# A change to a kernel

A Trainium2 kernel in raw Bass. Each change is traced through the code before it is run; then its result is given, and at the end why.

## The inputs

From the reference program:

~~~python
kernel_name = 'mk_lm_tower_d2_tok_ids512_r4_5a3b27'
~~~

The reference program's inputs, by name, type and shape:

~~~text
x: int32 [1, 2048]
L0_tok_conv_w: float32 [128, 8000, 3]
L0_attn_g: float32 [128]
L0_attn_W1: float32 [128, 128]
L0_attn_b1: float32 [128]
L0_attn_W2: float32 [128, 128]
L0_attn_b2: float32 [128]
L0_attn_dw_w: float32 [128, 128, 9]
L0_attn_dw_b: float32 [128]
L0_attn_pw_w: float32 [128, 128, 1]
L0_attn_pw_b: float32 [128]
L0_attn_Wi: float32 [128, 128]
L0_attn_bi: float32 [128]
L0_attn_Wr: float32 [128, 128]
L0_attn_br: float32 [128]
L0_attn_lam: float32 [128]
L0_attn_Wm1: float32 [128, 512]
L0_attn_bm1: float32 [512]
L0_attn_Wm2: float32 [512, 128]
L0_attn_bm2: float32 [128]
L0_ffn_Wg: float32 [128, 8]
L0_ffn_W1: float32 [8, 128, 128]
L0_ffn_b1: float32 [8, 128]
L0_ffn_W2: float32 [8, 128, 128]
L0_ffn_b2: float32 [8, 128]
L0_ffn_gamma: float32 [8, 128]
L0_ffn_beta: float32 [8, 128]
L1_attn_A: float32 [64, 64]
L1_attn_Bm: float32 [64, 128]
L1_attn_Cm: float32 [128, 64]
L1_attn_Dm: float32 [128, 128]
L1_attn_Wi: float32 [128, 128]
L1_attn_bi: float32 [128]
L1_attn_Wo: float32 [128, 128]
L1_attn_bo: float32 [128]
L1_attn_gamma: float32 [128]
L1_attn_beta: float32 [128]
L1_ffn_gate_w: float32 [16, 128]
L1_ffn_re_w1: float32 [16, 128, 512]
L1_ffn_re_b1: float32 [16, 512]
L1_ffn_re_w2: float32 [16, 512, 128]
L1_ffn_re_b2: float32 [16, 128]
L1_ffn_se_w1: float32 [2, 128, 512]
L1_ffn_se_b1: float32 [2, 512]
L1_ffn_se_w2: float32 [2, 512, 128]
L1_ffn_se_b2: float32 [2, 128]
~~~

## The kernel

This version passes the check below. Parts that the changes do not touch are left out, as marked.

~~~python
from contextlib import ExitStack
import concourse.bass as bass
from concourse import mybir
F32 = mybir.dt.float32
I32 = mybir.dt.int32
BF16 = mybir.dt.bfloat16
U32 = mybir.dt.uint32
ALU = mybir.AluOpType
ACT = mybir.ActivationFunctionType
AX = mybir.AxisListType
P = 128
T = 2048
NT = T // P
GT = 4
NG = NT // GT
GC = GT * P
TAPS0 = 3
K = 9
HALO = K // 2
MULT = 4
E0 = 8
E1 = 16
TOP1 = 4
SHARED = 2
ES = E1 + SHARED
FC = 4
NS = 64
LN_EPS = 1e-5
RMS_EPS = 1e-6
SQD = float(P) ** 0.5
SCAN_LEVELS = 7
POW_LEVELS = 4 + SCAN_LEVELS - 1
COLS = ["g", "b1", "b2", "dw_b", "pw_b", "bi", "br", "lam", "bm1_0", "bm1_1", "bm1_2", "bm1_3",
        "gamma", "beta"] + [f"moe_b1_{e}" for e in range(E0)]
ROW_BM2, ROW_BI, ROW_BO, ROW_B2, ROW_GAMMA = 0, 1, 2, 3, 3 + E0
ROWS = 3 + 2 * E0
FH = FC * P
XRING = 8
BODY = 2 * XRING
NACC = 2
RT = -(-(T * TOP1 // P + E1 - 1) // XRING) * XRING
LEAD = 2
GLEAD = 5
R_COMB = P
RW = P + E1
class BankQueue:
    def __init__(self, nc, ctx, name, banks, keys):
        self.banks = banks
        self.at = {key: n for n, key in enumerate(keys)}
        assert len(self.at) == len(keys)
        self.filled = ctx.enter_context(nc.semaphore(f"{name}_filled"))
        self.emptied = ctx.enter_context(nc.semaphore(f"{name}_emptied"))
        self.issued = 0
    def fill(self, pe, key):
        n = self.at[key]
        assert n == self.issued, (key, n, self.issued)
        self.issued += 1
        if n >= 2:
            pe.wait_ge(self.emptied, n - 1)
        return self.banks[n % 2]
    def full(self, eng, key):
        n = self.at[key]
        eng.wait_ge(self.filled, n + 1)
        return self.banks[n % 2]
    def taken(self, eng, key):
        eng.wait_ge(self.emptied, self.at[key] + 1)
def lm_tower_kernel(nc, ids, table, consts, cols, rows, attn_w, dw_w, wm1, wm2, moe_wg, moe_w1, moe_w2,
                    moe_beta, ssm_a, ssm_bT, ssm_c, ssm_d, ssm_wiT, ssm_woT, gate_wT, ffn_w1, ffn_w2, ffn_b1, ffn_b2,
                    consts_bf, slot_consts, rows_dram, sums_dram, out):
    with ExitStack() as ctx:
        def sb(name, shape, dt=F32):
            return ctx.enter_context(nc.sbuf_tensor(f"sb_{name}", shape, dt))
        def sem(name):
            return ctx.enter_context(nc.semaphore(name))
        ident = sb("ident", [P, P])
        iota = sb("iota", [P, E1])
        col = sb("col", [P, len(COLS)])
        row = sb("row", [P, ROWS * P])
        w_attn = sb("w_attn", [P, 5, P])
        w_conv = sb("w_conv", [P, K, P])
        b_conv = sb("b_conv", [P, 1])
        w_m1 = sb("w_m1", [P, MULT * P])
        w_m2 = sb("w_m2", [P, MULT, P])
        w_g0 = sb("w_g0", [P, E0])
        w_e1 = sb("w_e1", [P, E0, P])
        w_e2 = sb("w_e2", [P, E0, P])
        w_beta = sb("w_beta", [E0, P])
        w_a = sb("w_a", [NS, 2 * NS])
        w_bT = sb("w_bT", [P, NS])
        w_c = sb("w_c", [P, NS])
# ... lines 91 to 99 left out
        ones = sb("ones", [P, P], BF16)
        numbers = sb("numbers", [P, NT + 1 + P + RT])
        id1, spare1 = numbers[:, 0:NT], numbers[:, NT:NT + 1]
        pos_no, tile_no = numbers[:, NT + 1:NT + 1 + P], numbers[:, NT + 1 + P:]
        def column(name):
            n = COLS.index(name)
            return col[:, n:n + 1]
        def spread_row(at, n=1):
            return row[:, at * P:(at + n) * P]
# ... lines 109 to 111 left out
        h = sb("h", [P, NT, P])
        skip = sb("skip", [P, NT, P])
        x_row = sb("x_row", [P, NT, RW])
        xn = x_row[:, :, 0:P]
        xT = sb("xT", [P, NT * P])
        lpad = sb("lpad", [P, T + 2 * HALO])
        early = sb("early", [P, 4, T])
        gl, lx, rg, ig = (early[:, n, :] for n in range(4))
        late = sb("late", [P, 2, T])
        ra, rb = (late[:, n, :] for n in range(2))
        w_dw = late[:, 0, 0:K * P].rearrange("p (k c) -> p k c", c=P)
        zc = sb("zc", [P, 2, GC])
# ... lines 124 to 159 left out
        slot = sb("slot", [P, TOP1, NT], I32)
        past = area_pow[0:1, 0:RT * E1].rearrange("p (t e) -> p t e", e=E1)
        expert_f = sb("expert_f", [1, RT])
        expert_of = sb("expert_of", [1, RT], I32)
        spos = sb("spos", [P, TOP1, NT])
        stile = sb("stile", [P, TOP1, NT])
        slot_bits = sb("slot_bits", [P, TOP1, NT], I32)
        pos_hot = skip[:].rearrange("p (n k) c -> p n k c", k=TOP1)
        tile_hot = lpad[:, 0:4 * TOP1 * RT].rearrange("p (n k c) -> p n k c", n=4, k=TOP1)
        list_f = sb("list_f", [P, RT])
        unused = sb("unused", [P, RT])
        slot_list = sb("slot_list", [P, RT], I32)
        ids_in = sb("ids_in", [P, XRING], I32)
        xin = area_q[:, 0:XRING * RW].rearrange("p (n c) -> p n c", c=RW)
        xinT = area_q[:, XRING * RW:XRING * RW + 2 * P].rearrange("p (n c) -> p n c", c=P)
        yout = area_q[:, XRING * RW + 2 * P:XRING * RW + (2 + NACC) * P].rearrange("p (n c) -> p n c", c=P)
        w1_in = zc
        hT = sq[:].rearrange("p n (f c) -> p n f c", c=P)
        pst = ctx.enter_context(nc.psum_tensor("pst", [P, 8, GC], F32))
        bank = [pst[:, b, :] for b in range(8)]
        G, I = range(NG), range(NT)
        tr = BankQueue(nc, ctx, "transposed", bank[0:2],
                       [("xT_a", g) for g in G] + [("xT_b", g) for g in G] + [("xT_c", g) for g in G]
                       + [("combT0", g) for g in G] + [("xT_d", g) for g in G] + [("uT", g) for g in G]
                       + [("xT_e", g) for g in G] + [("list",)] + [("combT1", g) for g in G])
        ma = BankQueue(nc, ctx, "for_act", bank[2:4],
                       [("l2", g) for g in G] + [(w, c) for c in G for w in ("r", "i")]
                       + [("hid0", g, e) for g in G for e in range(E0)]
                       + [("hid1", g, e, f) for g in G for e in range(SHARED) for f in range(FC)])
        def ssm_keys(lo, hi):
            keys = []
            for i in range(lo, hi):
                keys += [("q", i)] + ([("pow", i)] if i < POW_LEVELS else [])
            return keys
        mv_keys = [("woC",), ("woD",)] + ssm_keys(0, NT // 2) + [("taps", n) for n in range(3)]
        mv_keys += [("l1", g) for g in G] + [("lx", c) for c in G] + ssm_keys(NT // 2, NT)
        mv_keys += [("wm1", g, m) for g in G for m in range(MULT)]
        mv_keys += [("state", i) for i in I] + [("carry", k) for k in range(SCAN_LEVELS)]
        mq = BankQueue(nc, ctx, "for_dve", bank[4:6], mv_keys)
        tm_keys = [("pT", g) for g in G] + [("out0", g) for g in G] + [("logit0", g) for g in G]
        tm_keys += [("y0", i, half) for i in range(2) for half in range(2)] + [("beta0", g) for g in G]
        tm_keys += [("y0", i, half) for i in range(2, NT) for half in range(2)]
        tm_keys += [("hm", g) for g in G] + [("y_ssm", g) for g in G] + [("logit1", g) for g in G]
        tm_keys += [("y1", 0), ("rank",), ("y1", 1), ("y1", 2), ("y1", 3)]
        tm_keys += [("b2", g) for g in G]
        tm = BankQueue(nc, ctx, "token_major", bank[6:8], tm_keys)
        ld_const = sem("ld_const")
        ld_ids = sem("ld_ids")
        ld_ssm = sem("ld_ssm")
        ld_attn = sem("ld_attn")
        ld_moe = sem("ld_moe")
        ld_rows = sem("ld_rows")
        ld_shared = sem("ld_shared")
        ld_w1 = sem("ld_w1")
        ld_w2 = sem("ld_w2")
        gathered_in = [sem(f"gathered_in{n}") for n in range(XRING)]
        blank_ready = sem("blank_ready")
        blank_stored = sem("blank_stored")
        rows_ready = sem("rows_ready")
        rows_stored = sem("rows_stored")
        pos_ready = sem("pos_ready")
        pos_hot_ready = sem("pos_hot_ready")
        tile_hot_ready = sem("tile_hot_ready")
        list_done = sem("list_done")
        ids_ready = sem("ids_ready")
        chosen_ready = sem("chosen_ready")
        slot_ready = sem("slot_ready")
        rx_filled, rx_emptied = sem("rx_filled"), sem("rx_emptied")
        rt_filled, rt_emptied = sem("rt_filled"), sem("rt_emptied")
        ry_filled, ry_emptied = sem("ry_filled"), sem("ry_emptied")
        summed = [sem(f"summed{a}") for a in range(NACC)]
        ld_sum = [sem(f"ld_sum{a}") for a in range(NACC)]
        dma_started = sem("dma_started")
        hid1_used = sem("hid1_used")
        total_ready = sem("total_ready")
        emb = [sem(f"emb{g}") for g in G]
        gate0 = sem("gate0")
        dve_step = sem("dve_step")
        pool_step = sem("pool_step")
        var_ready = sem("var_ready")
        std_ready = sem("std_ready")
        x_ready = sem("x_ready")
        lam_dve = sem("lam_dve")
        lam_act = sem("lam_act")
        ix_ready = sem("ix_ready")
        decay_ready = sem("decay_ready")
        prod_ready = sem("prod_ready")
        x1_ready = sem("x1_ready")
        ssq_ready = sem("ssq_ready")
        base_ready = sem("base_ready")
        gelu_ready = sem("gelu_ready")
        centered = sem("centered")
        exp0_ready = sem("exp0_ready")
        gate0_dve = sem("gate0_dve")
        comb0_ready = sem("comb0_ready")
        sq0_ready = sem("sq0_ready")
        sd0_ready = sem("sd0_ready")
        v0_ready = sem("v0_ready")
        moe_ready = sem("moe_ready")
        hb_ready = sem("hb_ready")
        h2_base = sem("h2_base")
        exp1_dve = sem("exp1_dve")
        exp1_act = sem("exp1_act")
        comb1_ready = sem("comb1_ready")
        acc_ready = sem("acc_ready")
        out_done = sem("out_done")
        X_A, X_B, X_C, X_D, X_U, X_E = (NG * n for n in range(6))
        V_A, V_C, V_D, V_U, V_E = (NG * n for n in range(5))
        hid0 = work[:, 0:2 * E0 * GC].rearrange("p (s e c) -> p s e c", s=2, e=E0)
        hidm = work[:, 0:2 * MULT * GC].rearrange("p (s e c) -> p s e c", s=2, e=MULT)
        hid1 = late[:].rearrange("p s (e c) -> p s e c", e=FC)
        YR = 8
        def y_of(n):
            return early[:, 0:2, :].rearrange("p a (n c) -> p (a n) c", c=GC)[:, n % YR, :]
        def z_of(n):
            return early[:, 2:4, :].rearrange("p a (n c) -> p (a n) c", c=GC)[:, n % YR, :]
        w_e1_all = early[:].rearrange("p a c -> p (a c)")
        w_e2_all = work
        sum_in = [skip[:].rearrange("p i d -> p (i d)"), xT[:], lpad[:, 0:T], ra]
        def routed_steps(eng, step, lead=LEAD):
            full = (RT - GLEAD - 1) // BODY
            for u in range(-lead, BODY):
                step(u, 0)
            with eng.Fori(1, full) as body:
                k = body * (BODY // XRING)
                for u in range(BODY):
                    step(u, k)
            for u in range(BODY * full, RT):
                step(u, 0)
        block = ctx.enter_context(nc.Block())
        @block.sync
        def _(sp):
            sp.dma_start(tok[:], ids).then_inc(ld_ids, 16)
            for dst, src in ((w_a, ssm_a), (w_c, ssm_c), (w_d, ssm_d), (w_oT, ssm_woT), (w_bT, ssm_bT),
                             (w_iT, ssm_wiT)):
                sp.dma_start(dst[:], src).then_inc(ld_ssm, 16)
            sp.dma_start(ident[:], consts[:, 0:P]).then_inc(ld_const, 16)
            sp.dma_start(iota[:], consts[:, P:P + E1]).then_inc(ld_const, 16)
            sp.dma_start(col[:], cols).then_inc(ld_const, 16)
            sp.dma_start(numbers[:], slot_consts).then_inc(ld_const, 16)
            sp.dma_start(w_attn[:], attn_w).then_inc(ld_attn, 16)
            sp.dma_start(w_dw, dw_w).then_inc(ld_attn, 16)
            sp.dma_start(w_m1[:], wm1).then_inc(ld_attn, 16)
            sp.dma_start(w_m2[:], wm2).then_inc(ld_attn, 16)
            sp.dma_start(row[:], rows.partition_broadcast(P)).then_inc(ld_rows, 16)
            for dst, src in ((w_g0, moe_wg), (w_e1, moe_w1), (w_e2, moe_w2), (w_beta, moe_beta),
                             (w_g1, gate_wT), (w_b2, ffn_b2)):
                sp.dma_start(dst[:], src).then_inc(ld_moe, 16)
            for dst, src in ((b1T, ffn_b1), (tri, consts_bf[:, 0:P]), (ones, consts_bf[:, P:2 * P])):
                sp.dma_start(dst[:], src).then_inc(ld_shared, 16)
            sp.wait_ge(blank_ready, 1)
            sp.wait_ge(x_ready, NG)
            sp.dma_start(rows_dram[T:T + P, :], blank[:]).then_inc(blank_stored, 16)
            for a in range(NACC):
                sp.dma_start(sums_dram[a].rearrange("(n p) c -> p n c", p=P),
                             blank[:, 0:P].unsqueeze(1).to_broadcast([P, NT + 1, P])).then_inc(blank_stored, 16)
            sp.wait_ge(tm.filled, tm.at[("y0", NT - 1, 1)] + 1)
            sp.dma_start(w_sh1[:], ffn_w1[:, E1:ES, :]).then_inc(ld_shared, 16)
            sp.dma_start(w_sh2[:], ffn_w2[:, E1:ES, :]).then_inc(ld_shared, 16)
            sp.dma_start(w_e2_all[:], ffn_w2[:, 0:E1, :].rearrange("p e f -> p (e f)")).then_inc(ld_w2, 16)
            sp.wait_ge(moe_ready, NT)
            sp.dma_start(w_e1_all, ffn_w1[:, 0:E1, :].rearrange("p e f -> p (e f)")).then_inc(ld_w1, 16)
            sp.wait_ge(rows_ready, 1)
            sp.dma_start(rows_dram[0:T, :].rearrange("(p i) c -> p (i c)", i=NT),
                         x_row[:].rearrange("p i c -> p (i c)")).then_inc(rows_stored, 16)
            for a in range(NACC):
                sp.wait_ge(summed[a], 16 * (RT // NACC))
                if a == 0:
                    sp.wait_ge(ry_filled, RT)
                sp.dma_start(sum_in[a], sums_dram[a][0:T, :].rearrange("(p i) d -> p (i d)", i=NT)
                             ).then_inc(ld_sum[a], 16)
            sp.wait_ge(total_ready, 1)
            sp.dma_start(out[0].rearrange("(p i) d -> p i d", i=NT), h[:]).then_inc(out_done, 16)
            sp.wait_ge(out_done, 16)
        @block.gpsimd
        def _(pool):
            steps = [0]
            def link(ins):
                steps[0] += 1
                ins.then_inc(pool_step, 1)
                pool.wait_ge(pool_step, steps[0])
            nc.gpsimd.memset(blank[:], 0.0).then_inc(blank_ready, 1)
            link(nc.gpsimd.memset(gathered[:, NT + 1, :], 0.0))
            pool.wait_ge(ld_ids, 16)
            for j in range(NT + 2):
                n = P - 1 if j == NT + 1 else P
                g = max(0, min((j - 2) // GT, NG - 1))
                pool.indirect_dma_start(
                    out=gathered[0:n, j, :], out_offset=None, in_=table,
                    in_offset=bass.IndirectOffsetOnAxis(ap=tok[0:n, j:j + 1], axis=0)).then_inc(emb[g], 16)
            pool.wait_ge(ld_rows, 16)
            for g in G:
                s = slice(g * GT, (g + 1) * GT)
                pool.wait_ge(x1_ready, g + 1)
                link(nc.gpsimd.tensor_tensor(h[:, s, :], h[:, s, :], skip[:, s, :], ALU.add))
                nc.gpsimd.tensor_tensor(
                    h[:, s, :], h[:, s, :],
                    spread_row(ROW_BM2).unsqueeze(1).to_broadcast([P, GT, P]), ALU.add).then_inc(base_ready, 1)
            for n in range(2 * NT):
                tm.taken(pool, ("y0", n // 2, n % 2))
                if n >= YR:
                    pool.wait_ge(moe_ready, (n - YR) // 2 + 1)
                nc.gpsimd.tensor_tensor(z_of(n), y_of(n), spread_row(ROW_GAMMA + 4 * (n % 2), 4),
                                        ALU.mult).then_inc(v0_ready, 1)
            for g in G:
                s = slice(g * GT, (g + 1) * GT)
                pool.wait_ge(x_ready, X_D + g + 1)
                nc.gpsimd.tensor_tensor(
                    h[:, s, :], h[:, s, :],
                    spread_row(ROW_BO).unsqueeze(1).to_broadcast([P, GT, P]), ALU.add).then_inc(h2_base, 1)
            pool.wait_ge(pos_ready, 1)
            for i in I:
                if i >= 4:
                    pool.wait_ge(list_done, i - 3)
                for k in range(TOP1 // 2):
                    ins = nc.gpsimd.tensor_scalar(tile_hot[:, i % 4, k, :], tile_no, stile[:, k, i:i + 1],
                                                  id1[:, i:i + 1], ALU.is_equal, ALU.mult)
                ins.then_inc(tile_hot_ready, 1)
            pool.wait_ge(rows_stored, 16)
            pool.wait_ge(blank_stored, 16 * (1 + NACC))
            def gather_rows(n, k):
                pool.wait_ge(ids_ready, n + 1 + k * XRING)
                if n >= XRING or not isinstance(k, int):
                    pool.wait_ge(ry_emptied, n + 1 - XRING + k * XRING)
                pool.sem_inc(dma_started, 1)
                pool.indirect_dma_start(
                    out=xin[:, n % XRING, :], out_offset=None, in_=rows_dram,
                    in_offset=bass.IndirectOffsetOnAxis(ap=ids_in[:, n % XRING:n % XRING + 1], axis=0)
                    ).then_inc(gathered_in[n % XRING], 16)
            def add_rows(n, k):
                a = n % NACC
                pool.wait_ge(ry_emptied, n + 1 + k * XRING)
                if n >= NACC or not isinstance(k, int):
                    pool.wait_ge(summed[a], 16 * (n // NACC + k * (XRING // NACC)))
                pool.sem_inc(dma_started, 1)
                pool.indirect_dma_start(
                    out=sums_dram[a],
                    out_offset=bass.IndirectOffsetOnAxis(ap=ids_in[:, n % XRING:n % XRING + 1], axis=0),
                    in_=yout[:, a, :], in_offset=None, compute_op=ALU.add).then_inc(summed[a], 16)
            def step(s, k):
                if s + GLEAD < RT and s + GLEAD >= 0:
                    gather_rows(s + GLEAD, k)
                if s >= 0:
                    add_rows(s, k)
            routed_steps(pool, step, GLEAD)
        @block.scalar
        def _(act):
            def root(first, g):
                s = slice(g * GT, (g + 1) * GT)
                act.wait_ge(var_ready, first + g + 1)
                if first == V_A:
                    nc.scalar.activation(nrm[:, s], mv[:, s, 1], ACT.Sqrt, scale=float(P))
                nc.scalar.activation(std[:, s], mv[:, s, 1], ACT.Sqrt, bias=eps_ln).then_inc(std_ready, 1)
            def take_xT(key, g, scale=None, bias=None):
                src = tr.full(act, (key, g))
                dst = xT[:, g * GC:(g + 1) * GC]
                if scale is None:
                    nc.scalar.copy(dst, src).then_inc(tr.emptied, 1)
                elif bias is None:
                    nc.scalar.activation(dst, src, ACT.Copy, scale=scale).then_inc(tr.emptied, 1)
                else:
                    nc.scalar.activation(dst, src, ACT.Identity, scale=scale, bias=bias).then_inc(tr.emptied, 1)
            eps_ln = LN_EPS
# ... lines 423 to 436 left out
            for c in G:
                s = slice(c * GC, (c + 1) * GC)
                for key, dst, b in (("r", rg, "br"), ("i", ig, "bi")):
                    src = ma.full(act, (key, c))
                    nc.scalar.activation(dst[:, s], src, ACT.Sigmoid, bias=column(b)).then_inc(ma.emptied, 1)
                ma.taken(act, ("r", c))
                nc.scalar.activation(ra[:, s], rg[:, s], ACT.Exp, scale=lamv[:, 8:9]).then_inc(decay_ready, 1)
                nc.scalar.activation(rb[:, s], rg[:, s], ACT.Exp, scale=lamv[:, 9:10]).then_inc(decay_ready, 1)
                act.wait_ge(decay_ready, 3 * c + 2)
                nc.scalar.activation(rb[:, s], rb[:, s], ACT.Sqrt, scale=-1.0, bias=1.0).then_inc(decay_ready, 1)
            for g in G:
                act.wait_ge(x1_ready, g + 1)
                for i in range(g * GT, (g + 1) * GT):
                    last = nc.scalar.activation(sq[:, 0, (i % GT) * P:(i % GT + 1) * P], skip[:, i, :],
                                                ACT.Square, accum_out=nrm[:, i:i + 1])
                last.then_inc(ssq_ready, 1)
                act.wait_ge(ssq_ready, 2 * g + 1)
                s = slice(g * GT, (g + 1) * GT)
                nc.scalar.activation(std[:, s], nrm[:, s], ACT.Sqrt).then_inc(ssq_ready, 1)
            for g in G:
# ... lines 457 to 469 left out
            def hidden0(g, e):
                if g >= 2 and e == 0:
                    act.wait_ge(tm.filled, tm.at[("y0", (g - 1) * GT - 1, 1)] + 1)
                src = ma.full(act, ("hid0", g, e))
                nc.scalar.activation(hid0[:, g % 2, e, :], src, ACT.Relu,
                                     bias=column(f"moe_b1_{e}")).then_inc(ma.emptied, 1)
            def squares(i):
                for half in range(2):
                    tm.taken(act, ("y0", i, half))
                    y = y_of(2 * i + half)
                    for q in range(4):
                        e = 4 * half + q
                        ins = nc.scalar.activation(sq[:, half, q * P:(q + 1) * P], y[:, q * P:(q + 1) * P],
                                                   ACT.Square, accum_out=ss[:, i, e:e + 1])
                ins.then_inc(sq0_ready, 1)
                act.wait_ge(sq0_ready, i + 1)
                nc.scalar.activation(ss[:, i, :], ss[:, i, :], ACT.Sqrt, scale=1.0 / P,
                                     bias=eps_ln).then_inc(sd0_ready, 1)
# ... lines 488 to 514 left out
            def hidden1(g, e):
                n = g * SHARED + e
                if g and e < SHARED - 1:
                    act.wait_ge(hid1_used, g)
                elif g:
                    act.wait_ge(tm.filled, tm.at[("y1", g - 1)] + 1)
                for f in range(FC):
                    b = (E1 + e) * FC + f
                    src = ma.full(act, ("hid1", g, e, f))
                    nc.scalar.activation(hid1[:, n % 2, f, :], src, ACT.Gelu,
                                         bias=b1T[:, b:b + 1]).then_inc(ma.emptied, 1)
# ... lines 526 to 535 left out
            src = tr.full(act, ("list",))
            nc.scalar.copy(list_f[:], src[:, 0:RT]).then_inc(tr.emptied, 1)
            for g in G:
                src = tr.full(act, ("combT1", g))
                nc.scalar.copy(combT[:, g * GC:(g + 1) * GC], src[0:ES, :]).then_inc(tr.emptied, 1)
            act.wait_ge(slot_ready, 1)
            def step(s, k):
                n = s + 1
                if n < 0 or n >= RT:
                    return
                at = k * XRING + n
                act.wait_ge(rt_filled, at + 1)
                e = act.value_load(expert_of[0:1, bass.ds(at, 1)], min_val=0, max_val=E1 - 1)
                for f in range(FC):
                    ins = nc.scalar.activation(hT[:, n % 2, f, :], bank[4 + n % 2][:, f * P:(f + 1) * P],
                                               ACT.Gelu, bias=b1T[:, bass.ds(e * FC + f, 1)])
                ins.then_inc(rt_emptied, 1)
            routed_steps(act, step)
        @block.vector
        def _(dve):
            steps = [0]
            def mark(ins):
                steps[0] += 1
                ins.then_inc(dve_step, 1)
            def settle():
                dve.wait_ge(dve_step, steps[0])
            def link(ins):
                mark(ins)
                settle()
            def stats(src, g):
                for i in range(g * GT, (g + 1) * GT):
                    ins = nc.vector.bn_stats(bn[:, i, :], src[:, i, :])
                link(ins)
                for i in range(g * GT, (g + 1) * GT):
                    ins = nc.vector.bn_aggr(mv[:, i, :], bn[:, i, :])
                ins.then_inc(var_ready, 1)
            def normalise(src, dst, first, g, scale=None, signal=True):
                s = slice(g * GT, (g + 1) * GT)
                if scale is None:
                    dve.wait_ge(std_ready, first + g + 1)
# ... lines 576 to 580 left out
                if signal:
                    ins.then_inc(x_ready, 1)
                else:
                    mark(ins)
            def copy_out(queue, key, dst, rows=P, width=GC):
                src = queue.full(dve, key)
                nc.vector.tensor_copy(dst, src[0:rows, 0:width]).then_inc(queue.emptied, 1)
            dve.wait_ge(ld_const, 64)
            mark(nc.vector.memset(lpad[:, 0:HALO], 0.0))
            mark(nc.vector.memset(lpad[:, HALO + T:], 0.0))
            mark(nc.vector.memset(carry[:, 0:1], 0.0))
            link(nc.vector.memset(comb[:, :, E1:ES], 1.0 / SHARED))
# ... lines 593 to 614 left out
            def ssm_copies(lo, hi):
                for i in range(lo, hi):
                    copy_out(mq, ("q", i), qT[:, i, :], NS, P)
                    if i < POW_LEVELS:
                        copy_out(mq, ("pow", i), powers[:, i + 1, :], NS, 2 * NS)
            def embed(g):
                s = slice(g * GT, (g + 1) * GT)
                dve.wait_ge(emb[g], 16 * ((GT + 2) if g == 0 else GT))
                if g == 0:
                    link(nc.vector.memset(gathered[0:1, 0, :], 0.0))
                link(nc.vector.tensor_tensor(h[:, s, :], gathered[:, g * GT:(g + 1) * GT, 0:P],
                                             gathered[:, g * GT + 1:(g + 1) * GT + 1, P:2 * P], ALU.add))
                link(nc.vector.tensor_tensor(h[:, s, :], h[:, s, :],
                                             gathered[:, g * GT + 2:(g + 1) * GT + 2, 2 * P:3 * P], ALU.add))
                stats(h, g)
            def norms_a(g):
                s = slice(g * GT, (g + 1) * GT)
                dve.wait_ge(std_ready, V_A + g + 1)
                link(nc.vector.reciprocal(rstd[:, s], std[:, s]))
                link(nc.vector.tensor_tensor(qs[:, s], nrm[:, s], rstd[:, s], ALU.mult))
                link(nc.vector.tensor_scalar(qs[:, s], qs[:, s], RMS_EPS, None, ALU.add))
                link(nc.vector.reciprocal(qs[:, s], qs[:, s]))
                link(nc.vector.scalar_tensor_tensor(out=qs[:, s], in0=qs[:, s], scalar=SQD, in1=rstd[:, s],
                                                    op0=ALU.mult, op1=ALU.mult))
                normalise(h, xn, V_A, g, scale=qs)
# ... lines 640 to 647 left out
            for n in range(3):
                k = slice(4 * n, min(4 * n + 4, K))
                src = mq.full(dve, ("taps", n))[:, 0:(k.stop - k.start) * P]
                if n == 2:
# ... lines 652 to 658 left out
            for g in G:
                normalise(h, skip, V_A, g, scale=rstd, signal=False)
            def centre_experts():
                dve.wait_ge(ld_moe, 96)
                link(nc.vector.tensor_reduce(wmean[:, 0:E0], w_e2[:], AX.X, ALU.add))
                link(nc.vector.tensor_reduce(wmean[:, E0:], spread_row(ROW_B2, E0).rearrange("p (e d) -> p e d", e=E0),
                                             AX.X, ALU.add))
                link(nc.vector.tensor_scalar(wmean[:], wmean[:], 1.0 / P, None, ALU.mult))
                for e in range(E0):
                    mark(nc.vector.tensor_scalar(w_e2[:, e, :], w_e2[:, e, :], wmean[:, e:e + 1], None, ALU.subtract))
                    b = spread_row(ROW_B2 + e)
                    ins = nc.vector.tensor_scalar(b, b, wmean[:, E0 + e:E0 + e + 1], None, ALU.subtract)
                ins.then_inc(centered, 1)
            for g in G:
                src = mq.full(dve, ("l1", g)).rearrange("f (i p) -> f i p", i=GT)
                dst = lpad[:, HALO:HALO + T].rearrange("f (p i) -> f i p", i=NT)[:, g * GT:(g + 1) * GT, :]
                nc.vector.tensor_scalar(dst, src, column("b1"), None, ALU.add).then_inc(mq.emptied, 1)
            def recur(c):
                s = slice(c * GC, (c + 1) * GC)
                ma.taken(dve, ("i", c))
                link(nc.vector.tensor_tensor(ig[:, s], ig[:, s], lx[:, s], ALU.mult))
                dve.wait_ge(decay_ready, 3 * (c + 1))
                link(nc.vector.tensor_tensor(ig[:, s], ig[:, s], rb[:, s], ALU.mult))
                before = lx[:, c * GC - 1:c * GC] if c else 0.0
                link(nc.vector.tensor_tensor_scan(lx[:, s], ra[:, s], ig[:, s], before, ALU.mult, ALU.add))
            for c in G:
                src = mq.full(dve, ("lx", c))
# ... lines 686 to 694 left out
            for g in G:
                s = slice(g * GT, (g + 1) * GT)
                nc.vector.tensor_tensor(prod[:, g * GC:(g + 1) * GC].rearrange("f (i p) -> f i p", i=GT),
                                        lx[:].rearrange("f (p i) -> f i p", i=NT)[:, s, :],
                                        gl[:, g * GC:(g + 1) * GC].rearrange("f (i p) -> f i p", i=GT),
                                        ALU.mult).then_inc(prod_ready, 1)
            for g in G:
                s = slice(g * GT, (g + 1) * GT)
                src = tm.full(dve, ("pT", g)).rearrange("p (i f) -> p i f", i=GT)
                nc.vector.tensor_tensor(skip[:, s, :], src, skip[:, s, :], ALU.add).then_inc(tm.emptied, 1)
                tm.taken(dve, ("pT", g))
                link(nc.vector.tensor_copy(qs[:, s], rstd[:, s]))
                dve.sem_inc(x1_ready, 1)
            for g in G:
                s = slice(g * GT, (g + 1) * GT)
                dve.wait_ge(ssq_ready, 2 * g + 2)
                link(nc.vector.tensor_scalar(qs[:, s], std[:, s], RMS_EPS, None, ALU.add))
                link(nc.vector.reciprocal(qs[:, s], qs[:, s]))
                for i in range(g * GT, (g + 1) * GT):
                    ins = nc.vector.tensor_scalar(xn[:, i, :], skip[:, i, :], qs[:, i:i + 1], SQD,
                                                  ALU.mult, ALU.mult)
                ins.then_inc(x_ready, 1)
            def take_out0(g):
                s = slice(g * GT, (g + 1) * GT)
                dve.wait_ge(base_ready, g + 1)
                src = tm.full(dve, ("out0", g)).rearrange("p (i f) -> p i f", i=GT)
                nc.vector.tensor_tensor(h[:, s, :], src, h[:, s, :], ALU.add).then_inc(tm.emptied, 1)
                tm.taken(dve, ("out0", g))
                stats(h, g)
# ... lines 724 to 754 left out
            def one_hot(dst, tmp, k, weight, n, keep=None):
                out_ = dst if k == 0 else tmp
                io = iota[:, 0:n].unsqueeze(1).to_broadcast([P, NT, n])
                hit = out_ if keep is None else keep
                link(nc.vector.tensor_tensor(hit, io, topf[:, :, k:k + 1].to_broadcast([P, NT, n]), ALU.is_equal))
                link(nc.vector.tensor_tensor(out_, hit, weight.to_broadcast([P, NT, n]), ALU.mult))
                if k:
                    link(nc.vector.tensor_tensor(dst, dst, tmp, ALU.add))
# ... lines 763 to 766 left out
            def take_y(n):
                if n >= YR:
                    dve.wait_ge(sd0_ready, (n - YR) // 2 + 1)
                    dve.wait_ge(v0_ready, n - YR + 1)
                src = tm.full(dve, ("y0", n // 2, n % 2))
                nc.vector.tensor_tensor(y_of(n), src, spread_row(ROW_B2 + 4 * (n % 2), 4),
                                        ALU.add).then_inc(tm.emptied, 1)
# ... lines 774 to 791 left out
            for g in G:
                s = slice(g * GT, (g + 1) * GT)
                src = tm.full(dve, ("beta0", g)).rearrange("p (i f) -> p i f", i=GT)
                nc.vector.tensor_tensor(h[:, s, :], src, h[:, s, :], ALU.add).then_inc(tm.emptied, 1)
# ... lines 796 to 803 left out
            for g in G:
                s = slice(g * GT, (g + 1) * GT)
                src = tm.full(dve, ("hm", g)).rearrange("p (i f) -> p i f", i=GT)
                nc.vector.tensor_tensor(skip[:, s, :], src,
                                        spread_row(ROW_BI).unsqueeze(1).to_broadcast([P, GT, P]),
                                        ALU.add).then_inc(tm.emptied, 1)
                tm.taken(dve, ("hm", g))
                stats(skip, g)
            for g in G:
                normalise(skip, xn, V_U, g)
            for i in I:
                copy_out(mq, ("state", i), st[:, i, :], NS, P)
# ... lines 816 to 825 left out
            for g in G:
                s = slice(g * GT, (g + 1) * GT)
                dve.wait_ge(h2_base, g + 1)
                src = tm.full(dve, ("y_ssm", g)).rearrange("p (i f) -> p i f", i=GT)
# ... lines 830 to 832 left out
            def take_shared(g):
                s = slice(g * GT, (g + 1) * GT)
                src = tm.full(dve, ("y1", g)).rearrange("p (i f) -> p i f", i=GT)
                nc.vector.scalar_tensor_tensor(out=h[:, s, :], in0=src, scalar=1.0 / SHARED, in1=h[:, s, :],
                                               op0=ALU.mult, op1=ALU.add).then_inc(tm.emptied, 1)
# ... lines 838 to 873 left out
            nc.vector.tensor_tensor(chosen[:], hot[:], choice[:, 3], ALU.add).then_inc(chosen_ready, 1)
            nc.vector.tensor_copy(x_row[:, :, R_COMB:], comb[:, :, 0:E1]).then_inc(rows_ready, 1)
            mark(nc.vector.memset(cnt[:, 5, :], 1.0))
            take_shared(0)
# ... lines 878 to 913 left out
            take_shared(2)
            link(nc.vector.tensor_tensor(past[:], tile_no[0:1, :].unsqueeze(2).to_broadcast([1, RT, E1]),
                                         cnt[0:1, 2, :].unsqueeze(1).to_broadcast([1, RT, E1]), ALU.is_ge))
            link(nc.vector.tensor_reduce(expert_f[:], past[:], AX.X, ALU.add))
            link(nc.vector.tensor_scalar(expert_of[:], expert_f[:], float(E1 - 1), None, ALU.min))
            tr.taken(dve, ("list",))
            link(nc.vector.tensor_scalar(unused[:], list_f[:], 0.0, spare1, ALU.is_equal, ALU.mult))
            link(nc.vector.scalar_tensor_tensor(out=list_f[:], in0=list_f[:], scalar=-1.0, in1=unused[:],
                                                op0=ALU.add, op1=ALU.add))
            nc.vector.tensor_copy(slot_list[:], list_f[:]).then_inc(slot_ready, 1)
            take_shared(3)
            for g in G:
                s = slice(g * GT, (g + 1) * GT)
                src = tm.full(dve, ("b2", g)).rearrange("p (i f) -> p i f", i=GT)
                nc.vector.tensor_tensor(h[:, s, :], src, h[:, s, :], ALU.add).then_inc(tm.emptied, 1)
            tm.taken(dve, ("b2", NG - 1))
            dve.wait_ge(slot_ready, 1)
            dve.wait_ge(ld_w1, 16)
            loaded = {}
            def expert(n, k):
                if (n, id(k)) not in loaded:
                    loaded[n, id(k)] = dve.value_load(expert_of[0:1, bass.ds(n + k * XRING, 1)],
                                                      min_val=0, max_val=E1 - 1)
                return loaded[n, id(k)]
            def step(s, k):
                n = s + LEAD
                if 0 <= n < RT:
                    e = expert(n, k)
                    if n >= 2 or not isinstance(k, int):
                        dve.wait_ge(rt_filled, n - 1 + k * XRING)
                    nc.vector.tensor_copy(w1_in[:, n % 2, :], w_e1_all[:, bass.ds(e * FH, FH)])
                    dve.wait_ge(rx_filled, n + 1 + k * XRING)
                    nc.vector.tensor_copy(xinT[:, n % 2, :], bank[n % 2][:, 0:P]).then_inc(rx_emptied, 1)
                n = s
                if n >= 0:
                    a = n % NACC
                    e = expert(n, k)
                    dve.wait_ge(ry_filled, n + 1 + k * XRING)
                    if n >= NACC or not isinstance(k, int):
                        dve.wait_ge(summed[a], 16 * (n // NACC + k * (XRING // NACC)))
                    nc.vector.tensor_scalar(yout[:, a, :], bank[6 + n % 2][:, 0:P],
                                            xin[:, n % XRING, bass.ds(e + R_COMB, 1)], None,
                                            ALU.mult).then_inc(ry_emptied, 1)
                n = s + GLEAD + 1
                if n < RT:
                    if n >= XRING or not isinstance(k, int):
                        dve.wait_ge(summed[n % NACC], 16 * (n // NACC + 1 + (k - 1) * (XRING // NACC)))
                    nc.vector.tensor_copy(ids_in[:, n % XRING:n % XRING + 1],
                                          slot_list[:, bass.ds(n + k * XRING, 1)]).then_inc(ids_ready, 1)
            routed_steps(dve, step, GLEAD + 1)
            total = h[:].rearrange("p i d -> p (i d)")
            for a in range(NACC):
                dve.wait_ge(ld_sum[a], 16)
                ins = nc.vector.tensor_tensor(total, total, sum_in[a], ALU.add)
                if a < NACC - 1:
                    link(ins)
                else:
                    ins.then_inc(total_ready, 1)
        @block.tensor
        def _(pe):
            def mm(out_, lhsT, rhs, start=True, stop=True):
                return nc.tensor.matmul(out_, lhsT, rhs, start=start, stop=stop)
            def transpose_group(key, g, first):
                pe.wait_ge(x_ready, first + g + 1)
                dst = tr.fill(pe, (key, g))
                for j in range(GT):
                    ins = nc.tensor.transpose(dst[:, j * P:(j + 1) * P], xn[:, g * GT + j, :], ident[:])
                ins.then_inc(tr.filled, 1)
            pe.wait_ge(ld_ssm, 96)
            A, AT = w_a[:, 0:NS], w_a[:, NS:2 * NS]
            dst = mq.fill(pe, ("woC",))
            mm(dst[0:NS, 0:P], w_c[:], w_oT[:]).then_inc(mq.filled, 1)
            dst = mq.fill(pe, ("woD",))
            mm(dst[:, 0:P], w_d[:], w_oT[:]).then_inc(mq.filled, 1)
            def ssm_products(lo, hi):
                for i in range(lo, hi):
                    mq.taken(pe, ("q", i - 1) if i else ("woC",))
                    dst = mq.fill(pe, ("q", i))
                    mm(dst[0:NS, 0:P], A, qT[:, i - 1, :] if i else woC[:]).then_inc(mq.filled, 1)
                    if i < POW_LEVELS:
                        if i:
                            mq.taken(pe, ("pow", i - 1))
                        N, NT_ = (A, AT) if i == 0 else (powers[:, i, 0:NS], powers[:, i, NS:2 * NS])
                        dst = mq.fill(pe, ("pow", i))
                        mm(dst[0:NS, 0:NS], NT_, N)
                        mm(dst[0:NS, NS:2 * NS], N, NT_).then_inc(mq.filled, 1)
            ssm_products(0, NT // 2)
            pe.wait_ge(ld_const, 64)
            pe.wait_ge(ld_attn, 64)
            for n in range(3):
                dst = mq.fill(pe, ("taps", n))
                for k in range(4 * n, min(4 * n + 4, K)):
                    ins = mm(dst[:, (k - 4 * n) * P:(k - 4 * n + 1) * P], w_dw[:, k, :], w_attn[:, 2, :])
                if n == 2:
                    ins = mm(dst[:, P:P + 1], w_attn[:, 2, :], column("dw_b"))
                ins.then_inc(mq.filled, 1)
            for g in G:
                transpose_group("xT_a", g, X_A)
            for g in G:
                tr.taken(pe, ("xT_a", g))
                x = xT[:, g * GC:(g + 1) * GC]
                mm(mq.fill(pe, ("l1", g)), w_attn[:, 0, :], x).then_inc(mq.filled, 1)
                mm(ma.fill(pe, ("l2", g)), w_attn[:, 1, :], x).then_inc(ma.filled, 1)
            mq.taken(pe, ("l1", NG - 1))
            for c in range(NG + 1):
                for k in range(K):
                    if c < NG:
                        dst = mq.fill(pe, ("lx", c)) if k == 0 else dst
                        ins = mm(dst, w_conv[:, k, :], lpad[:, c * GC + k:c * GC + k + GC], k == 0, k == K - 1)
                    if c >= 1 and k == 2:
                        mq.taken(pe, ("lx", c - 1))
# ... lines 1025 to 1039 left out
            for g in range(NG + 1):
# ... lines 1041 to 1044 left out
                for j in range(MULT):
                    if g < NG:
                        mm(mq.fill(pe, ("wm1", g, j)), w_m1[:, j * P:(j + 1) * P],
                           xT[:, g * GC:(g + 1) * GC]).then_inc(mq.filled, 1)
                    if g >= 1:
                        mq.taken(pe, ("wm1", g - 1, MULT - 1))
# ... lines 1051 to 1058 left out
            for g in G:
                tr.taken(pe, ("xT_c", g))
                dst = tm.fill(pe, ("logit0", g))
                for j in range(GT):
                    i = g * GT + j
                    ins = mm(dst[:, j * E0:(j + 1) * E0], xT[:, i * P:(i + 1) * P], w_g0[:])
                ins.then_inc(tm.filled, 1)
            def combine_transposed(key, n, ready):
                pe.wait_ge(ready, 1)
                for g in G:
                    dst = tr.fill(pe, (key, g))
                    for j in range(GT):
                        ins = nc.tensor.transpose(dst[0:n, j * P:(j + 1) * P], comb[:, g * GT + j, 0:n], ident[:])
                    ins.then_inc(tr.filled, 1)
            def weighted_rows(key, ckey, n, w):
                for g in G:
                    tr.taken(pe, (ckey, g))
                    dst = tm.fill(pe, (key, g))
                    for j in range(GT):
                        i = g * GT + j
                        ins = mm(dst[:, j * P:(j + 1) * P], combT[0:n, i * P:(i + 1) * P], w[:])
                    ins.then_inc(tm.filled, 1)
            def hidden0(g, e):
                mm(ma.fill(pe, ("hid0", g, e)), w_e1[:, e, :], xT[:, g * GC:(g + 1) * GC]).then_inc(ma.filled, 1)
            def outputs0(i):
                for half in range(2):
                    dst = tm.fill(pe, ("y0", i, half))
                    for q in range(4):
                        e = 4 * half + q
                        ins = mm(dst[:, q * P:(q + 1) * P], hid0[:, (i // GT) % 2, e, (i % GT) * P:(i % GT + 1) * P],
                                 w_e2[:, e, :])
                    ins.then_inc(tm.filled, 1)
# ... lines 1091 to 1105 left out
            for g in G:
                tr.taken(pe, ("xT_d", g))
                dst = tm.fill(pe, ("hm", g))
                for j in range(GT):
                    i = g * GT + j
                    ins = mm(dst[:, j * P:(j + 1) * P], xT[:, i * P:(i + 1) * P], w_iT[:])
                ins.then_inc(tm.filled, 1)
            for g in G:
                transpose_group("uT", g, X_U)
            for i in I:
                if i % GT == 0:
                    tr.taken(pe, ("uT", i // GT))
                dst = mq.fill(pe, ("state", i))[0:NS, 0:P]
                ins = mm(dst, w_bT[:], xT[:, i * P:(i + 1) * P], True, i == 0)
                if i:
                    mq.taken(pe, ("state", i - 1))
# ... lines 1122 to 1131 left out
            for g in G:
                dst = tm.fill(pe, ("y_ssm", g))
                for j in range(GT):
                    i = g * GT + j
                    d = dst[:, j * P:(j + 1) * P]
                    mm(d, xT[:, i * P:(i + 1) * P], woD[:], True, False)
                    mm(d, st[:, i, :], woC[:], False, False)
                    ins = mm(d, carry[:, 0:P], qT[:, i, :], False, True)
# ... lines 1140 to 1142 left out
            for g in G:
                tr.taken(pe, ("xT_e", g))
                dst = tm.fill(pe, ("logit1", g))
                for j in range(GT):
                    i = g * GT + j
                    ins = mm(dst[:, j * E1:(j + 1) * E1], xT[:, i * P:(i + 1) * P], w_g1[:])
                ins.then_inc(tm.filled, 1)
            def hidden1(g, e):
                for f in range(FC):
                    mm(ma.fill(pe, ("hid1", g, e, f)), w_sh1[:, e, f * P:(f + 1) * P],
                       xT[:, g * GC:(g + 1) * GC]).then_inc(ma.filled, 1)
            def ranks():
                pe.wait_ge(chosen_ready, 1)
                dst = tm.fill(pe, ("rank",))
                mm(dst[:, 0:NT * E1], tri[:], chosen[:].rearrange("p i e -> p (i e)"), True, False)
                for d in range(1, NT):
                    mm(dst[:, d * E1:NT * E1], ones[:], chosen[:, 0:NT - d, :].rearrange("p i e -> p (i e)"),
                       False, d == NT - 1)
                for i in I:
                    ins = mm(dst[:, NT * E1:(NT + 1) * E1], ones[:], chosen[:, i, :], i == 0, i == NT - 1)
                ins.then_inc(tm.filled, 1)
            def list_tiles(lo, hi):
                for i in range(lo, hi):
                    dst = tr.fill(pe, ("list",)) if i == 0 else tr.banks[tr.at[("list",)] % 2]
                    pe.wait_ge(pos_hot_ready, i + 1)
                    pe.wait_ge(tile_hot_ready, i + 1)
                    for k in range(TOP1):
                        ins = mm(dst[:, 0:RT], pos_hot[:, i % 4, k, :], tile_hot[:, i % 4, k, :],
                                 i == 0 and k == 0, i == NT - 1 and k == TOP1 - 1)
                    ins.then_inc(tr.filled if i == NT - 1 else list_done, 1)
            pe.wait_ge(ld_shared, 80)
            hidden1(0, 0)
# ... lines 1175 to 1202 left out
            def free(emptied, n, k):
                if n >= 2 or not isinstance(k, int):
                    pe.wait_ge(emptied, n - 1 + k * XRING)
            def step(s, k):
                n = s + LEAD
                if n < RT:
                    pe.wait_ge(gathered_in[n % XRING], 16 * (n // XRING + 1 + k))
                    free(rx_emptied, n, k)
                    nc.tensor.transpose(bank[n % 2][:, 0:P], xin[:, n % XRING, 0:P],
                                        ident[:]).then_inc(rx_filled, 1)
                n = s + 1
                if 0 <= n < RT:
                    pe.wait_ge(rx_emptied, n + 1 + k * XRING)
                    free(rt_emptied, n, k)
# ... lines 1217 to 1221 left out
                if n >= 0:
# ... lines 1223 to 1225 left out
                    for f in range(FC):
                        ins = mm(bank[6 + n % 2][:, 0:P], hT[:, n % 2, f, :],
                                 w_e2_all[:, bass.ds(e * FH + f * P, P)], f == 0, f == FC - 1)
                    ins.then_inc(ry_filled, 1)
            routed_steps(pe, step)
def kernel(**inputs):
# ... lines 1232 to 1247 left out
    numbers = np.concatenate([np.arange(T).reshape(P, NT) + 1, T + 1 + np.arange(P)[:, None],
                              np.tile(np.arange(P), (P, 1)), np.tile(np.arange(RT), (P, 1))], axis=1)
# ... lines 1250 to 1283 left out
    args = [nc.dram_tensor(f"in_{k}", a.shape, mybir.dt.from_np(a.dtype), kind="ExternalInput").ap()
            for k, a in arrays.items()]
    args.append(nc.dram_tensor("rows", (T + P, RW), F32, kind="Internal").ap())
    args.append([nc.dram_tensor(f"sums{a}", (T + P, P), F32, kind="Internal").ap() for a in range(NACC)])
    args.append(nc.dram_tensor("out", (1, T, P), F32, kind="ExternalOutput").ap())
# ... lines 1289 to 1292 left out
~~~

## The check

Each version is built for the chip and then run in the instruction-level simulator with its race detector on. The run must end, and the outputs must be finite and agree with the reference within bounds. A version can fail by a data race, a semaphore race, a deadlock, NaN or inf, wrong values, a read of memory that it has not written, or a refusal by the build. The simulator fills memory that was never written with NaN and refuses most reads of bytes that still belong to an earlier tile.

## Change 1, to the kernel above

~~~diff
--- before.py
+++ after.py
@@ -37,7 +37,7 @@
 FH = FC * P
 XRING = 8
 BODY = 2 * XRING
-NACC = 2
+NACC = 4
 RT = -(-(T * TOP1 // P + E1 - 1) // XRING) * XRING
 LEAD = 2
 GLEAD = 5
@@ -228,7 +228,7 @@
         rt_filled, rt_emptied = sem("rt_filled"), sem("rt_emptied")
         ry_filled, ry_emptied = sem("ry_filled"), sem("ry_emptied")
         summed = [sem(f"summed{a}") for a in range(NACC)]
-        ld_sum = [sem(f"ld_sum{a}") for a in range(NACC)]
+        ld_sum = [[sem(f"ld_sum{a}_{n}") for n in range(2)] for a in range(NACC)]
         dma_started = sem("dma_started")
         hid1_used = sem("hid1_used")
         total_ready = sem("total_ready")
@@ -275,7 +275,9 @@
             return early[:, 2:4, :].rearrange("p a (n c) -> p (a n) c", c=GC)[:, n % YR, :]
         w_e1_all = early[:].rearrange("p a c -> p (a c)")
         w_e2_all = work
-        sum_in = [skip[:].rearrange("p i d -> p (i d)"), xT[:], lpad[:, 0:T], ra]
+        sum_in = [skip[:].rearrange("p i d -> p (i d)"), xT[:], lpad[:, 0:T],
+                  x_row[:].rearrange("p i c -> p (i c)")[:, 0:T]]
+        halves = [slice(0, T // 2), slice(T // 2, T)]
         def routed_steps(eng, step, lead=LEAD):
             full = (RT - GLEAD - 1) // BODY
             for u in range(-lead, BODY):
@@ -324,13 +326,15 @@
                          x_row[:].rearrange("p i c -> p (i c)")).then_inc(rows_stored, 16)
             for a in range(NACC):
                 sp.wait_ge(summed[a], 16 * (RT // NACC))
-                if a == 0:
-                    sp.wait_ge(ry_filled, RT)
-                sp.dma_start(sum_in[a], sums_dram[a][0:T, :].rearrange("(p i) d -> p (i d)", i=NT)
-                             ).then_inc(ld_sum[a], 16)
-            sp.wait_ge(total_ready, 1)
-            sp.dma_start(out[0].rearrange("(p i) d -> p i d", i=NT), h[:]).then_inc(out_done, 16)
-            sp.wait_ge(out_done, 16)
+                for n, half in enumerate(halves):
+                    sp.dma_start(sum_in[a][:, half],
+                                 sums_dram[a][0:T, :].rearrange("(p i) d -> p (i d)", i=NT)[:, half]
+                                 ).then_inc(ld_sum[a][n], 16)
+            for n, half in enumerate(halves):
+                sp.wait_ge(total_ready, n + 1)
+                sp.dma_start(out[0].rearrange("(p i) d -> p (i d)", i=NT)[:, half],
+                             h[:].rearrange("p i d -> p (i d)")[:, half]).then_inc(out_done, 16)
+            sp.wait_ge(out_done, 32)
         @block.gpsimd
         def _(pool):
             steps = [0]
@@ -963,12 +967,13 @@
             routed_steps(dve, step, GLEAD + 1)
             total = h[:].rearrange("p i d -> p (i d)")
             for a in range(NACC):
-                dve.wait_ge(ld_sum[a], 16)
-                ins = nc.vector.tensor_tensor(total, total, sum_in[a], ALU.add)
-                if a < NACC - 1:
-                    link(ins)
-                else:
-                    ins.then_inc(total_ready, 1)
+                for n, half in enumerate(halves):
+                    dve.wait_ge(ld_sum[a][n], 16)
+                    ins = nc.vector.tensor_tensor(total[:, half], total[:, half], sum_in[a][:, half], ALU.add)
+                    if a < NACC - 1:
+                        link(ins)
+                    else:
+                        ins.then_inc(total_ready, 1)
         @block.tensor
         def _(pe):
             def mm(out_, lhsT, rhs, start=True, stop=True):
~~~

### Trace

1. The diff, hunk by hunk.
 - `NACC = 4`: changes `yout` in `area_q`, `summed`, `sums_dram`, the blank stores, and every `n % NACC` and `XRING // NACC`.
 - `ld_sum` becomes a 4×2 table of semaphores.
 - `sum_in` replaces `ra` by the first 2048 flat columns of `x_row`; `halves` is two slices of 1024 columns.
 - SP: the wait `ry_filled, RT` goes; eight half loads; two half stores of `out`; `out_done` is awaited at 32.
 - DVE: eight half adds into `h`; `total_ready` reaches 2.

2. Constants. `T * TOP1 // P + E1 - 1` is 64 + 15 = 79, so RT = 80. `full` is (80 - 5 - 1) // 16 = 4, so the bodies are static u up to 15, loop values 1 to 3 with k = 2, 4, 6, then static u from 64 to 79. BODY = 16 and XRING = 8 are multiples of 4, so `n % NACC` computed from the static n is the true residue in every loop trip. 80 // 4 = 20 adds land on each accumulator.

3. Pool accumulates. `pool.wait_ge(summed[a], 16 * (n // NACC + k * (XRING // NACC)))`.
 - n = 4, k = 0: `summed[0] >= 16`; add 0 has landed.
 - Loop k = 2, u = 0 is global 16: value 16 * (0 + 4) = 64; adds 0, 4, 8, 12 have landed, four in all.
 - n = 79: `summed[3] >= 16 * 19 = 304`; nineteen earlier adds on accumulator 3.
 The Trainium skill's DMA page warns that two DMAs in flight on one semaphore can fill each other's count, and that an accumulate loses writes beside another access to the same bytes. Each `summed[a]` has one add in flight, and each `sums_dram[a]` is its own DRAM tensor, so the four adds in flight touch neither shared counts nor shared bytes.

4. `yout` reuse. DVE writes `yout[:, a, :]` for n after `summed[a] >= 16 * (n // NACC + ...)`, the same numbers as in step 3: add n - 4 has read slot a. The add in turn waits `ry_emptied, n + 1 + k * XRING`, so it reads after the write. The ring closes both ways.

5. `ids_in` reuse. Is the formula with `(k - 1)` still right at four accumulators? Slot n % 8 was last read by add n - 8.
 - n = 8, k = 0: 16 * (2 + 1 - 2) = 16 on `summed[0]`: add 0. Right.
 - n = 12: 16 * (3 + 1 - 2) = 32: adds 0 and 4. Right, since slot 4 belonged to 4.
 - k = 2, n = 6 (global 22): 16 * (1 + 1 + 2) = 64 on `summed[2]`: adds 2, 6, 10, 14. Global 14 is 22 - 8. Right.
 - n = 79: 16 * (19 + 1 - 2) = 288 on `summed[3]`: eighteen adds, the last being 71. Right.
 Gather n - 8 read the same slot earlier and finished before its tile could be transposed, hence before that tile's add.

6. Could the new waits form a cycle? At step s DVE waits for add s + 6 - 8 = s - 2, which needs `ry_emptied` from DVE step s - 2, already issued. Pool at step s gathers s + 5, whose ids come from DVE step s - 1, which waits add s - 3, issued two pool steps earlier. The `yout` wait moved from n - 2 to n - 4, so it is only looser. No cycle appears.

7. Space of `yout`. It starts at 8 * 144 + 256 = 1408 and ends at 1408 + 512 = 1920 columns, 256 more than before. `area_q` is allocated in lines left out, so its size cannot be read; nothing printed gives another name to columns 1664 to 1920. If `qT`, [NS, NT, P], lies there, its PE reads in `y_ssm` precede the routed steps on the PE queue, and DVE waits `ry_filled` from a later PE matmul, whose completion follows since matmuls complete in program order.

8. Blank stores. SP loops over four `sums_dram`, each + 16, and Pool waits `16 * (1 + NACC)` = 80 = the full sum of all five. The four DRAM tensors are made by the list over `range(NACC)`. All are zeroed before the first add.

9. The removed `ry_filled, RT` wait. Now the load into `skip` may start when `summed[0]` is 320, that is after add 76, while tiles 77 to 79 are running. What do those tiles touch? PE: `xin`, `ident`, `w1_in` (`zc`), `xinT`, `hT` (`sq`), `work`, `expert_of`, banks. ACT: `hT`, `b1T`, `expert_of`. DVE: `expert_of`, `early`, `w1_in`, `xinT`, `xin`, banks, with `yout`, `ids_in`, `slot_list`. None of the names is `skip`, `xT`, `lpad` or `x_row`, each its own `sb` tensor.
 Older uses: `pos_hot` (`skip`) and `tile_hot` (`lpad`, columns 0 to 1279) are read by PE in the list matmuls, whose result DVE needs for `slot_list`, before any id exists. `xT` is read by `hidden1`, whose outputs `take_shared(3)` consumes before the routed steps. Add 76 descends from all of those through `slot_ready`, `ids_ready` and `ry_emptied`. Dropping `ra` leaves `late` untouched here.

10. `x_row` as a load target, the new alias. Its readers are the PE transposes of `xn`, the last of them `xT_e`, and SP's own store to `rows_dram`. The store's `rows_stored` 16 is awaited by Pool before any gather, and `summed[3]` at 320 descends from those gathers; the transposes precede the routed work on PE. DVE's last write to `x_row`, `rows_ready`, precedes the store. So the load overwrites dead bytes. The flat row has 16 * 144 = 2304 columns, and 0:2048 fits; the gathers read the DRAM copy, and the routing weights come from `xin`.

11. Half loads. `(p i) d -> p (i d)` merges contiguous dims: partition step 2048, then 1024 columns at offset 0 or 1024. Both sides are [128, 1024]. Each `ld_sum[a][n]` has one DMA and one wait at 16, so no shared count. SP awaits `summed[a] >= 320`, all twenty adds, before reading `sums_dram[a]`.

12. DVE sums. `h` was last written by DVE in `b2`, and `tm.taken(dve, ("b2", NG - 1))` covers it. For a = 0 to 2 each half is linked by its own `dve_step` value; at a = 3 half 0 increments `total_ready` to 1 and half 1 to 2, different bytes. Does the increment of half 1 possibly meet SP's first wait? Both come from VectorE, which the Trainium skill calls strict FIFO, and increments are attached to the adds, so value 1 is half 0's. SP reads half 0 of `h` while DVE writes half 1: disjoint. `out_done` totals 32 over two stores and only 32 is awaited, so no partial count is trusted.

13. Smaller items. Semaphores grow by eight from under a hundred, against the 256 on the core, of which some are reserved. The adds take two SBUF fp32 operands starting at partition 0, which is legal. Adding in four partial sums changes only fp32 rounding.

14. Weighing. No fault was found. The riskiest new access is the early load into `skip` and `x_row` without `ry_filled`; it is closed by `sp.wait_ge(summed[a], 16 * (RT // NACC))`, which descends from every earlier reader. The residual doubt is the unseen size and neighbours of `area_q`. The forecast is that it passes.

Verdict before the run: it passes the check (chance of passing: 88 in 100).

### Result

The version passed the check.

## Why change 1 passed

A near version failed with a semaphore race:

~~~text
SemaphoreRace: DVE (I-6668) waits for semaphore $146 ld_sum0 >= 16, which can be met by SP (I-93) (incremented it to 16) and also by SP (I-94) (incremented it to 32): on hardware the wait may pass after either.
~~~

From that version to this one:

~~~diff
--- before.py
+++ after.py
@@ -229,5 +229,5 @@
         ry_filled, ry_emptied = sem("ry_filled"), sem("ry_emptied")
         summed = [sem(f"summed{a}") for a in range(NACC)]
-        ld_sum = [sem(f"ld_sum{a}") for a in range(NACC)]
+        ld_sum = [[sem(f"ld_sum{a}_{n}") for n in range(2)] for a in range(NACC)]
         dma_started = sem("dma_started")
         hid1_used = sem("hid1_used")
@@ -327,8 +327,8 @@
             for a in range(NACC):
                 sp.wait_ge(summed[a], 16 * (RT // NACC))
-                for half in halves:
+                for n, half in enumerate(halves):
                     sp.dma_start(sum_in[a][:, half],
                                  sums_dram[a][0:T, :].rearrange("(p i) d -> p (i d)", i=NT)[:, half]
-                                 ).then_inc(ld_sum[a], 16)
+                                 ).then_inc(ld_sum[a][n], 16)
             for n, half in enumerate(halves):
                 sp.wait_ge(total_ready, n + 1)
@@ -969,5 +969,5 @@
             for a in range(NACC):
                 for n, half in enumerate(halves):
-                    dve.wait_ge(ld_sum[a], 16 * (n + 1))
+                    dve.wait_ge(ld_sum[a][n], 16)
                     ins = nc.vector.tensor_tensor(total[:, half], total[:, half], sum_in[a][:, half], ALU.add)
                     if a < NACC - 1:
~~~

The place that could most easily have broken is the pair of half loads per accumulator. SP issues both for one `a` with nothing between them, so two DMAs are in flight at once.

In the near version both incremented `ld_sum[a]`, and DVE waited `16 * (n + 1)`. The message names DVE's wait `ld_sum0 >= 16` and the two SP increments, to 16 and to 32, that can meet it: after 16 DVE cannot tell which half has landed. The Trainium skill's DMA page gives the chip's reason. A DMA's 16 increments come from engines that finish independently, and with two DMAs on one semaphore the second's early increments can fill the count for the first. DVE could then add a half of `sum_in[a]` that is still stale.

The passing version has `ld_sum = [[sem(f"ld_sum{a}_{n}") for n in range(2)] for a in range(NACC)]`. Each half load increments its own semaphore by 16, and `dve.wait_ge(ld_sum[a][n], 16)` has one DMA that can meet it.

The rule comes from the message and from the skill page, which asks for one semaphore per in-flight slot. The two stores may share `out_done` because only the full 32 is awaited. A run on a chip: not run.

The trace in hindsight. The forecast was right. Step 11 decided it: each `ld_sum[a][n]` has one DMA and one wait at 16; step 12 gives the reason `out_done` at 32 is safe.

One step carries a false count. Step 6 says "Pool at step s gathers s + 5, whose ids come from DVE step s - 1, which waits add s - 3, issued two pool steps earlier": ids for s + 5 do wait add s - 3, but that add belongs to Pool step s - 3, three steps earlier. The order still holds.

Step 7 rested on left-out lines for the size and neighbours of `area_q`; the pass settles that doubt for the simulator. Step 14 ranked the early load as riskiest, not the half loads.

To carry over. When one DMA is split into pieces that are awaited piece by piece, check that each piece in flight has its own semaphore; a shared one is sound where the full total is awaited, or where each increment that a wait did not count is ordered after that wait or after the increments it counted.
